# A change to a kernel

A Trainium2 kernel in raw Bass. Each change is traced through the code before it is run; then its result is given, and at the end why.

## The inputs

From the reference program:

~~~python
kernel_name = 'mk_pixart_seq_d1_seqx_r2_338e10'
~~~

The reference program's inputs, by name, type and shape:

~~~text
x: float32 [1, 4096, 512]
ctx_1024: float32 [1, 3202, 512]
cond_1024: float32 [1, 512]
L0_xcond_Wq: float32 [512, 512]
L0_xcond_bq: float32 [512]
L0_xcond_Wkv: float32 [512, 1024]
L0_xcond_bkv: float32 [1024]
L0_xcond_Wp: float32 [512, 512]
L0_xcond_bp: float32 [512]
L0_xcond_Wss_q: float32 [512, 1024]
L0_xcond_bss_q: float32 [1024]
L0_xcond_Wss_kv: float32 [512, 1024]
L0_xcond_bss_kv: float32 [1024]
~~~

## The kernel

This version passes the check below. Parts that the changes do not touch are left out, as marked.

~~~python
from contextlib import ExitStack
import concourse.bass as bass
from concourse import mybir
P = 128
F32 = mybir.dt.float32
I32 = mybir.dt.int32
ALU = mybir.AluOpType
ACT = mybir.ActivationFunctionType
AX_X = mybir.AxisListType.X
AX_XY = mybir.AxisListType.XY
RMAX = bass.bass_isa.ReduceOp.max
ds = bass.ds
# ... lines 13 to 16 left out
def cross_attention(nc, x, ctx, cond, Wq, bq, Wkv, bkv, Wp, bp, Wss_q, bss_q, Wss_kv, bss_kv, out):
    _, LQ, H = x.shape
    LKV = ctx.shape[1]
    DH = H // NH
    FT = H // P
    HG = P // DH
    NG = NH // HG
    QB = 512
    HB = QB // 2
    NB = LQ // QB
    TPB = QB // P
    NT = LKV // P
    TAIL = LKV - NT * P
    CT = 5
    NC = NT // CT
    KB = -(-LKV // QB)
    RING = 3
    PR = 5
    ADDS = NT - 1
    UNITS = NG * NB
    SCALE = float(DH) ** -0.5
    LT = P + TAIL
    assert DH == 32 and HG == 4 and NG == 4 and TAIL * HG <= 32 and NT % PR == 0 and NT % CT == 0
    assert LKV - (KB - 1) * QB == LT and KB == NB - 1 and KB % 2 == 1 and NT == 25
# ... lines 41 to 58 left out
    def rows_of(h):
        return slice(h * DH, (h + 1) * DH)
    def halves_of(half):
        return slice(half * HB, (half + 1) * HB)
    def attention():
        with ExitStack() as st:
            def sb(name, shape, dt=F32):
                return st.enter_context(nc.sbuf_tensor(name, shape, dt))
            def sem(name):
                return st.enter_context(nc.semaphore(name))
# ... lines 69 to 74 left out
            ks = sb("ks", [P, NT * P])
            vg = sb("vg", [P, NT, P])
# ... lines 77 to 86 left out
            ones = sb("ones", [P, DH])
# ... lines 88 to 99 left out
            s_max = sb("s_max", [P, NG])
            g_max = sb("g_max", [P, NG])
            shift = sb("shift", [P, NG])
            shift_t = sb("shift_t", [P, 1])
            p_tail = sb("p_tail", [P, QB])
            l_sb = sb("l_sb", [P, QB])
            r_sb = sb("r_sb", [P, QB])
            l_blk = sb("l_blk", [P, QB * NH // P])
            l_t = sb("l_t", [P, 2, QB * NH // P])
            l_a = sb("l_a", [P, QB * NH // P])
            l_c = sb("l_c", [P, QB * NH // P])
            r_blk = sb("r_blk", [P, QB * NH // P])
            l_tops = sb("l_tops", [P, 2, NB + 1])
            l_top = sb("l_top", [P, 2])
            l_ok = sb("l_ok", [P, 3])
            o_all = sb("o_all", [P, NG, QB])
            arena = sb("arena", [P, 14 * W])
            def part(i):
# ... lines 118 to 125 stand in the diff
            y_sb = part(11).rearrange("p (j f) -> p j f", j=TPB)
            wkv = arena[:, 0:2 * W].rearrange("p (t n) -> p t n", t=FT)
            wss_kv = arena[:, 2 * W:4 * W].rearrange("p (t n) -> p t n", t=FT)
            wss_q = arena[:, 4 * W:6 * W].rearrange("p (t n) -> p t n", t=FT)
            ct = [part(6 + i).rearrange("p (t q) -> p t q", t=FT) for i in range(2)]
            cin = [part(8 + i).rearrange("p (j f) -> p j f", j=TPB) for i in range(2)]
            k_st = [part(10 + i).rearrange("p (t q) -> p t q", t=FT) for i in range(2)]
            v_st = [part(12 + i).rearrange("p (j f) -> p j f", j=TPB) for i in range(2)]
            bank = st.enter_context(nc.psum_tensor("bank", [P, 8, 512], F32))
            consts = sem("consts")
            fills = sem("fills")
            cond_in = sem("cond_in")
            bss_in = sem("bss_in")
            bp_in = sem("bp_in")
            bias_in = sem("bias_in")
            wss_in = [sem(f"wss_in{i}") for i in range(2)]
            wkv_in = [sem(f"wkv_in{i}") for i in range(2)]
            wq_in = sem("wq_in")
# ... lines 144 to 163 left out
            v_out = [sem(f"v_out{i}") for i in range(2)]
# ... lines 165 to 167 left out
            e_done = sem("e_done")
            pv_done = sem("pv_done")
            p_added = sem("p_added")
            job_done = sem("job_done")
            job_taken = sem("job_taken")
# ... lines 173 to 189 left out
            SEQ = [("c", 0), ("c", 1), ("x", 0)] + [("c", c) for c in range(2, KB)]
# ... lines 191 to 204 left out
            V_JOBS = 2 + 2 + TPB * (KB - 1) + 2
            OUT_CUTS = (0, 176, 344, QB)
            def schedule():
# ... lines 208 to 221 left out
                            if b > 0:
                                jobs.extend(("y", b - 1, 0, i) for i in range(2))
                        else:
                            if b > 0:
                                jobs.append(("y", b - 1, g, 0))
                            jobs.append(("l", u - 1))
                            if b > 0:
                                jobs.extend(("y", b - 1, g, i) for i in (1, 2))
                            if b + 1 < NB:
                                jobs.extend(("q", b + 1, g - 1, i) for i in range(2))
                        jobs.append(("o", u))
                jobs.append(("l", UNITS - 1))
                return {job: n for n, job in enumerate(jobs)}
            JOB = schedule()
            def o_bank(u):
                return 6 + u % 2
            def side_bank(u):
# ... lines 239 to 248 stand in the diff
                return slice(i * HB, (i + 1) * HB) if j == 0 else slice(OUT_CUTS[i], OUT_CUTS[i + 1])
            def y_last(b, j):
                return JOB["y", b, j, 1 if j == 0 else 2]
            x_items = 2 * NT + 1
            x_kt = kt[:, 0, 0:HG * TAIL]
            x_vt = vt[0:TAIL * HG, 0, :]
            x_qs = [qs[:, i, :] for i in range(2)]
            x_tail = [p_tail[0:TAIL * HG, :], qs[0:TAIL * HG, 2, :]]
            x_o = o_all[:, 0, :]
            x_blk = ones_blk[0:TAIL * HG, :, :]
            x_zero = shift[:, 0:1]
            m_row = r_sb
            row_tail = kt[:, 1, 0:HG * TAIL]
            row1 = bv_b[:, 0:P]
            m_part = ss_row[:, 0, 0:3 * HG * TPB].rearrange("p (a b) -> p a b", b=3)
            m_col = ss_row[:, 1, 0:HG * TPB]
            l_all = bss_b[:, :, :].rearrange("p a b -> p (a b)")
            r_all = xt[:, 0, :]
            x_ring, x_ops, x_lps = bank[:, 0:2 * RING, :], bank[:, 6, :], bank[:, 7, :]
            e_o = [part(i).rearrange("p (g q) -> p g q", g=NG) for i in (0, 1)]
            e_r = [part(i).rearrange("p (g q) -> p g q", g=NG) for i in (2, 3)]
            e_on = [part(i).rearrange("p (g q) -> p g q", g=NG) for i in (4, 5)]
            e_x = [part(i).rearrange("p (j f) -> p j f", j=TPB) for i in (6, 7)]
            e_y = [part(i).rearrange("p (j f) -> p j f", j=TPB) for i in (8, 9)]
# ... lines 273 to 304 left out
            class Unit:
                def __init__(self, G, half, par):
                    self.G, self.par = G, par
                    self.b = 2 * half + par
                    self.u = G * NB + self.b
                    self.use = G * (NB // 2) + half
            def scores_done(U, n):
                return U.u * x_items + n + 1
            def units(eng):
                with eng.Fori(0, NG) as g:
                    with eng.Fori(0, NB // 2) as half:
                        for par in range(2):
                            yield g, Unit(g, half, par)
# ... lines 318 to 321 left out
            def exact_sync(sp):
# ... lines 323 to 325 left out
                def load_keys(g):
# ... lines 327 to 332 left out
                    for h in range(HG):
                        sp.dma_start(x_kt[rows_of(h), h * TAIL:(h + 1) * TAIL],
                                     k_dram[ds(g * P + h * DH, DH), NT * P:LKV]).then_inc(x_tail_in, 16)
                        sp.dma_start(x_vt[TAIL * h:TAIL * (h + 1), h * DH:(h + 1) * DH],
                                     v_dram[NT * P:LKV, ds(g * P + h * DH, DH)]).then_inc(x_tail_in, 16)
# ... lines 338 to 344 left out
                with sp.Fori(0, NG) as g:
                    load_keys(g)
                    with sp.Fori(0, NB // 2) as half:
                        for par in range(2):
                            U = Unit(g, half, par)
# ... lines 350 to 352 left out
                sp.wait_ge(x_o_out, START + 16 * UNITS)
                sp.wait_ge(x_l_out, START + 16 * UNITS)
# ... lines 355 to 358 left out
                for i, par, b in exact_blocks(sp):
# ... lines 360 to 362 left out
                    for j in range(HG):
                        src = r_dram[:, cols].rearrange("(g j) q -> j g q", j=HG)[j:j + 1, :, :]
                        sp.dma_start(e_r[par][rows_of(j), :, :], src.broadcast_to([DH, NG, QB])).then_inc(x_or_in[par], 16)
# ... lines 366 to 390 left out
            def exact_tensor(pe):
                def scores(U, t, first=False):
                    if not first:
                        pe.wait_ge(x_e_done, U.u * x_items + 2 * t - 1)
                    for h in range(HG):
                        n, i = divmod(2 * t * 2 + h, 2)
                        mm = nc.tensor.matmul(x_ring[:, 2 * (n % RING) + i, :], ks[rows_of(h), t * P:(t + 1) * P],
                                              x_qs[U.par][rows_of(h), :], start=True, stop=False)
                    for h in range(HG):
                        n, i = divmod(2 * t * 2 + h, 2)
                        mm = nc.tensor.matmul(x_ring[:, 2 * (n % RING) + i, :], row1[rows_of(h), :],
                                              m_row[rows_of(h), :], start=False, stop=True)
# ... lines 403 to 410 left out
                def weigh(U, t):
                    pe.wait_ge(x_e_done, scores_done(U, 2 * t + 1))
                    if t == 0:
                        pe.wait_ge(x_o_taken, START + U.u)
                    for h in range(HG):
                        mm = nc.tensor.matmul(x_ops[rows_of(h), :], vg[:, t, rows_of(h)], pt[t % PR][:, h, :],
                                              start=(t == 0), stop=False, skip_group_check=True)
                    mm.then_inc(x_pv_done, 1)
                def weigh_tail(U):
                    pe.wait_ge(x_e_done, scores_done(U, x_items - 1))
                    nc.tensor.matmul(x_ops[:, :], x_vt, x_tail[U.par], start=False, stop=True,
                                     skip_group_check=True).then_inc(x_o_ready, 1)
                def denominators(U):
                    pe.wait_ge(x_l_taken, START + U.u)
                    pe.wait_ge(x_p_added, START + ADDS * (U.u + 1))
                    for h in range(HG):
                        nc.tensor.matmul(x_lps[rows_of(h), :], ones[:, :], acc[U.par][:, h, :],
                                         start=True, stop=False, skip_group_check=True)
                    nc.tensor.matmul(x_lps[:, :], x_blk.rearrange("p h d -> p (h d)"), x_tail[U.par], start=False, stop=True,
                                     skip_group_check=True).then_inc(x_l_ready, 1)
                def row_maxima(U):
# ... lines 432 to 436 left out
                    chunks = [slice(c * 512, min((c + 1) * 512, NT * P)) for c in range((NT * P + 511) // 512)]
                    for hs in range(HG * TPB):
                        h, sub = divmod(hs, TPB)
                        rows = rows_of(h)
                        q = x_qs[U.par][rows, sub * P:(sub + 1) * P]
                        for part in range(3):
                            pe.wait_ge(x_rows_taken, START + 3 * (HG * TPB * v + hs) + part - 2)
                            if part < 2:
                                for c in range(3 * part, 3 * part + 3):
# ... lines 446 to 460 left out
                for g, U in units(pe):
                    row_maxima(U)
                    scores(U, 0, True)
                    for t in range(NT):
                        if t < NT - 1:
# ... lines 466 to 468 left out
                        weigh(U, t)
                    weigh_tail(U)
                    denominators(U)
                for i, par, b in exact_blocks(pe):
                    pe.wait_ge(x_on_ready, START + b + 1)
                    for j in range(TPB):
                        pe.wait_ge(x_y_ready, START + TPB * (b - 2) + j + 1)
                        for g in range(NG):
                            mm = nc.tensor.matmul(bank[:, TPB * par + j, :], e_on[par][:, g, j * P:(j + 1) * P],
                                                  wp[:, g, :], start=(g == 0), stop=(g == NG - 1))
                        mm.then_inc(x_y_done, 1)
            def exact_scalar(act):
                act.wait_ge(x_consts, 4 + 2 * HG)
                for g, U in units(act):
                    for t in range(NT):
                        act.wait_ge(x_pv_done, START + NT * U.u + t - PR + 1)
                        if t < PR:
                            act.wait_ge(x_p_added, START + ADDS * (U.u - 1) + add_of(t + NT - PR))
                        else:
                            act.wait_ge(x_p_added, START + ADDS * U.u + add_of(t - PR))
                        for pair in range(2):
# ... lines 490 to 492 left out
                            nc.scalar.activation(pt[t % PR][:, 2 * pair:2 * pair + 2, :], x_ring[:, first:first + 2, :],
# ... lines 494 to 510 left out
            def exact_vector(dve):
                def row_maxima(U):
                    v = U.u
                    for hs in range(HG * TPB):
                        for part in range(3):
                            dve.wait_ge(x_rows_ready, 3 * (HG * TPB * v + hs) + part + 1)
                            src = x_ops[:, 0:P + TAIL] if part == 2 else \
                                x_ring[:, 3 * part:3 * part + 3, :].rearrange("p b n -> p (b n)")
                            nc.vector.reduce_max(m_part[:, hs, part:part + 1], src, AX_X).then_inc(x_rows_taken, 1)
# ... lines 520 to 527 left out
                for g, U in units(dve):
                    row_maxima(U)
                    sums = (acc[U.par], acc2)
                    for t in [1] + list(range(3, NT)):
                        k = add_of(t)
# ... lines 533 to 535 left out
                        elif k == 2:
                            dve.wait_ge(x_p_added, START + ADDS * U.u)
                        else:
                            dve.wait_ge(x_p_added, START + ADDS * U.u + k - 2)
                        a = sums[(k - 1) % 2]
                        nc.vector.tensor_tensor(a[:, :, :], (pt[t - 1] if k <= 2 else a)[:, :, :],
                                                pt[t % PR][:, :, :], ALU.add).then_inc(x_p_added, 1)
                    dve.wait_ge(x_p_added, START + ADDS * U.u + ADDS - 1)
                    nc.vector.tensor_tensor(sums[0][:, :, :], sums[0][:, :, :], acc2[:, :, :],
                                            ALU.add).then_inc(x_p_added, 1)
# ... lines 546 to 551 left out
                def add_residual(i, par, b):
                    dve.wait_ge(x_res_in[par], 16 * (i + 1))
                    dve.wait_ge(x_y_out[par], START + 16 * i)
                    nc.vector.tensor_tensor(e_x[par], e_x[par], bp_b[:, :].unsqueeze(1).broadcast_to([P, TPB, H]),
                                            ALU.add).then_inc(x_biased, 1)
                    dve.wait_ge(x_biased, b + 1)
                    for j in range(TPB):
                        dve.wait_ge(x_y_done, START + TPB * b + j + 1)
                        nc.vector.tensor_tensor(e_y[par][:, j, :], bank[:, TPB * par + j, :], e_x[par][:, j, :],
                                                ALU.add).then_inc(x_y_ready, 1)
# ... lines 562 to 570 left out
            with nc.Block() as block:
                @block.sync
                def _(sp):
                    def load_ctx(c):
                        if c >= 2:
                            sp.wait_ge(t_ready, FT * (seq_of(c - 2) + 1))
                        full = 1 if c == KB - 1 else TPB
                        sp.dma_start(cin[c % 2][:, 0:full, :], ctx2[c * QB:c * QB + full * P, :]
                                     .rearrange("(j p) f -> p j f", p=P)).then_inc(c_in[c % 2], 16)
                        if c == KB - 1:
                            sp.dma_start(cin[c % 2][0:TAIL, 1, :], ctx2[NT * P:LKV, :]).then_inc(c_in[c % 2], 16)
# ... lines 582 to 588 left out
                    def store_k(c):
                        n = QB if c < KB - 1 else LT
# ... lines 591 to 593 left out
                    def store_v(c):
                        full = TPB if c < KB - 1 else 1
                        sp.wait_ge(v_taken, v_before(seq_of(c)) + (TPB if c < KB - 1 else 2))
                        sp.dma_start(v_dram[c * QB:c * QB + full * P, :].rearrange("(j p) f -> p j f", p=P),
                                     v_st[c % 2][:, 0:full, :]).then_inc(v_out[c % 2], 16)
                        if c == KB - 1:
                            for q in range(HG):
                                sp.dma_start(v_dram[NT * P:LKV, q * P:(q + 1) * P],
                                             v_st[c % 2][q * DH:q * DH + TAIL, 1, q * P:(q + 1) * P]
                                             ).then_inc(v_out[c % 2], 16)
                    def load_kv(u, c):
                        if u > 0:
                            sp.wait_ge(pv_done, NT * (u - 1) + CT * (c + 1))
# ... lines 607 to 611 left out
                    def stored(c):
                        for par in range(2):
                            n = (c + 2 - par) // 2
                            sp.wait_ge(k_out[par], 16 * n)
                            sp.wait_ge(v_out[par], 16 * (n + (HG if c == KB - 1 and par == c % 2 else 0)))
# ... lines 617 to 651 left out
                    def load_r(b, heads):
# ... lines 653 to 656 left out
                        for h in range(HG):
                            src = r_dram[0:heads, b * QB:(b + 1) * QB].rearrange("(g j) q -> j g q", j=HG)[h:h + 1, :, :]
                            sp.dma_start(r_b[rows_of(h), 0:groups, :],
# ... lines 660 to 675 left out
                    for half in range(2):
                        sp.dma_start(wkv[:, :, half * H:(half + 1) * H],
                                     Wkv[:, half * H:(half + 1) * H].rearrange("(t p) n -> p t n", p=P)
                                     ).then_inc(wkv_in[half], 16)
# ... lines 680 to 694 left out
                    for c in range(2, KB):
                        if c + 2 < KB:
# ... lines 697 to 711 left out
                    stored(KB - 1)
                    load_kv(0, 4)
                    sp.wait_ge(consts, 5)
                    for g in range(NG):
                        for h in range(HG):
                            row = g * DH + h * TAIL
                            sp.dma_start(vt[row:row + TAIL, g, rows_of(h)],
                                         v_dram[NT * P:LKV, g * P + h * DH:g * P + (h + 1) * DH]).then_inc(vt_in, 16)
                    for b in range(NB):
                        for g in range(NG):
                            u = NG * b + g
                            more = u + 1 < UNITS
# ... lines 724 to 801 left out
                def _(pe):
                    def modulation_rows(w, n):
# ... lines 804 to 807 left out
                        for k in range(FT):
                            for c in range(HG):
                                mm = nc.tensor.matmul(bank[rows_of(c), 5 + 2 * (n % 2), 0:HB], silu_w[:, k, :],
                                                      src[:, k, c * HB:(c + 1) * HB], start=(k == 0), stop=(k == FT - 1))
                        mm.then_inc(v_done, 1)
                    def modulation_columns(w, n):
                        pe.wait_ge(v_taken, n)
                        for i in range(2):
                            mm = nc.tensor.matmul(bank[:, 5 + 2 * (n % 2), i:2 * FT:2], ss_row[:, w, i * P:(i + 1) * P],
                                                  ident[:, 0:P:DH], start=True, stop=True)
                        mm.then_inc(v_done, 1)
                    def transposes(s):
# ... lines 820 to 822 left out
                        for f in range(FT):
                            if s > 0:
                                pe.wait_ge(xt_ready, FT * (s - 1) + f + 1)
                            for j in range(TPB if c < KB - 1 else 2):
                                mm = nc.tensor.transpose(bank[:, f, j * P:(j + 1) * P], src[:, j, f * P:(f + 1) * P],
                                                         ident[:, :])
                            mm.then_inc(t_ready, 1)
                    def keys_or_queries(s, m):
# ... lines 831 to 834 left out
                        width = LT if kind == "c" and c == KB - 1 else QB
# ... lines 836 to 842 left out
                        for k in range(FT):
                            if m == 0:
                                pe.wait_ge(xt_ready, FT * s + k + 1)
                            mm = nc.tensor.matmul(bank[:, 4 + 2 * (n % 2), 0:width], w[:, k, m * P:(m + 1) * P],
                                                  src[:, k, 0:width], start=(k == 0), stop=(k == FT - 1))
                        mm.then_inc(kq_done, 1)
                    def values(s, j):
# ... lines 850 to 854 left out
                        for k in range(FT):
                            mm = nc.tensor.matmul(bank[:, 5 + 2 * (n % 2), :], ct[c % 2][:, k, j * P:(j + 1) * P],
                                                  wkv[:, k, H:2 * H], start=(k == 0), stop=(k == FT - 1))
                        mm.then_inc(v_done, 1)
                    def value_tail(s):
# ... lines 860 to 862 left out
                        for k in range(FT):
                            for q in range(HG):
                                mm = nc.tensor.matmul(bank[q * DH:q * DH + TAIL, 5 + 2 * (n % 2), 0:P],
                                                      ct[c % 2][:, k, P:LT], wkv[:, k, H + q * P:H + (q + 1) * P],
                                                      start=(k == 0), stop=(k == FT - 1), skip_group_check=True)
                        mm.then_inc(v_done, 1)
                    def sample():
                        pe.wait_ge(xt_ready, FT * (SAMPLE_AFTER + 2))
                        pe.wait_ge(kq_taken, kq_before(SAMPLE_AFTER) + FT)
                        for m in range(NG):
                            for h in range(HG):
                                mm = nc.tensor.matmul(bank[:, h, m * P:(m + 1) * P], k_st[0][rows_of(h), m, 0:P],
                                                      qs[rows_of(h), m, 0:P], start=True, stop=True)
# ... lines 876 to 881 left out
                    for s in range(N_SEQ):
                        kind, c = SEQ[s]
                        for i in range(FT):
# ... lines 885 to 887 left out
                            if kind == "c" and (c < KB - 1 or i == 0):
                                values(s, i)
                            if kind == "c" and c == KB - 1 and i == 1:
# ... lines 891 to 899 left out
                    def scores(u, t):
# ... lines 901 to 911 left out
                        for pair in range(2):
# ... lines 913 to 915 left out
                            for side in range(2):
                                out = slice(side * P // 2, (side + 1) * P // 2)
                                keys = slice(t * P + side * P // 2, t * P + (side + 1) * P // 2)
                                for h in (2 * pair, 2 * pair + 1):
                                    mm = nc.tensor.matmul(bank[out, 2 * (i % RING) + h % 2, :], ks[rows_of(h), keys],
                                                          qs[rows_of(h), g, :], start=True, stop=True)
                            mm.then_inc(s_ready, 1)
                    def weigh(u, t):
                        pe.wait_ge(e_done, items(u) + 2 * t + 2)
                        if t == 0 and u == 0:
                            pe.wait_ge(kq_taken, KQ_JOBS)
                        if t == 0 and u > 0:
                            pe.wait_ge(job_taken, JOB["o", u - 1])
                        for h in range(HG):
                            mm = nc.tensor.matmul(bank[rows_of(h), o_bank(u), :], vg[:, t, rows_of(h)],
                                                  pt[t % PR][:, h, :], start=(t == 0), stop=False, skip_group_check=True)
                        mm.then_inc(pv_done, 1)
                    def weigh_tail(u, half):
                        b, g = divmod(u, NG)
                        cols = halves_of(half)
                        pe.wait_ge(job_taken, JOB["p", b] + 1)
                        if u == 0:
                            pe.wait_ge(vt_in, 16 * NH)
                        for h in range(HG):
                            mm = nc.tensor.matmul(bank[rows_of(h), o_bank(u), cols], vt[:, g, rows_of(h)],
                                                  p_tail[:, cols], start=False, stop=True, skip_group_check=True)
                        if half == 1:
                            mm.then_inc(job_done, 1)
                    def free(job):
                        if JOB[job] > 0:
                            pe.wait_ge(job_taken, JOB[job])
                        else:
                            pe.wait_ge(v_taken, V_JOBS)
                    def project_queries(u, b, m, half, k):
                        job = ("q", b, m, half)
                        if k == 0:
                            free(job)
                        for c in range(HG):
                            col = m * P + c * DH
                            mm = nc.tensor.matmul(bank[rows_of(c), side_bank(u), halves_of(half)], wq[:, k, col:col + DH],
                                                  xt[:, k, halves_of(half)], start=(k == 0), stop=(k == FT - 1),
                                                  skip_group_check=True)
                        if k == FT - 1:
                            mm.then_inc(job_done, 1)
# ... lines 960 to 972 stand in the diff
                        free(("x", b, f))
                        if f == 0:
                            pe.wait_ge(x_ready, b)
                        for j in range(TPB):
                            mm = nc.tensor.transpose(bank[:, side_bank(u), j * P:(j + 1) * P],
                                                     xin[:, j, f * P:(f + 1) * P], ident[:, :])
                        mm.then_inc(job_done, 1)
                    def tail_scores(u, b):
                        free(("p", b))
                        if b == 0:
                            pe.wait_ge(kt_ready, HG)
                        for g in range(NG):
                            mm = nc.tensor.matmul(bank[rows_of(g), side_bank(u), :], kt[:, g, :], qs[:, g, :],
                                                  start=True, stop=True, skip_group_check=True)
                        mm.then_inc(job_done, 1)
                    def output(u, b, j, i, k):
                        job = ("y", b, j, i)
# ... lines 990 to 995 left out
                        for c in range(HG):
                            row = j * P + c * DH
                            mm = nc.tensor.matmul(bank[rows_of(c), side_bank(u), cols], on[:, k, row:row + DH],
                                                  wp[:, k, cols], start=(k == 0), stop=(k == NG - 1),
                                                  skip_group_check=True)
                        if k == NG - 1:
                            mm.then_inc(job_done, 1)
                    def first_side(u, b, t):
                        if b > 0:
                            if t < 4:
                                project_queries(u, b, 3, 0, t)
                            if 4 <= t < 6:
                                denominators(u, u - 1, t - 4)
                            if 6 <= t < 10:
                                project_queries(u, b, 3, 1, t - 6)
                            if 16 <= t < 20:
                                output(u, b - 1, 0, 0, t - 16)
                            if 20 <= t < 24:
                                output(u, b - 1, 0, 1, t - 20)
                        if b + 1 < NB and t in (10, 12, 13, 14):
# ... lines 1016 to 1023 stand in the diff
                                output(u, b - 1, g, 0, t)
                            if 6 <= t < 10:
                                output(u, b - 1, g, 1, t - 6)
                            if 10 <= t < 14:
                                output(u, b - 1, g, 2, t - 10)
                        if 4 <= t < 6:
                            denominators(u, u - 1, t - 4)
                        if b + 1 < NB:
                            if 14 <= t < 18:
# ... lines 1033 to 1040 stand in the diff
                        b, g = divmod(u, NG)
                        for t in range(NT):
                            if t + 1 < NT:
# ... lines 1044 to 1054 stand in the diff
                            mm = nc.tensor.matmul(bank[:, j, :], on[:, k, j * P:(j + 1) * P], wp[:, k, :],
                                                  start=(k == 0), stop=(k == NG - 1), skip_group_check=True)
                        if NG - 1 in groups:
                            mm.then_inc(part_done, 1)
                    pe.wait_ge(on_ready, last + 1)
# ... lines 1060 to 1066 stand in the diff
                                         start=True, stop=False, skip_group_check=True)
                    for h in range(HG):
                        mm = nc.tensor.matmul(bank[rows_of(h), side_bank(UNITS), :], ones_blk[:, h, :], p_tail[:, :],
                                              start=False, stop=True, skip_group_check=True)
                    mm.then_inc(job_done, 1)
                    for j in range(2, TPB):
                        last_output(j, range(NG - 1))
                    pe.wait_ge(on_ready, last + 2)
                    for j in range(TPB):
                        last_output(j, [NG - 1])
                    pe.wait_ge(range_step, 3)
                    pe.wait_ge(job_taken, JOB["l", UNITS - 1] + 1)
                    nc.tensor.matmul(bank[0:1, 7, 0:1], l_ok[:, 2:3], ones[:, 0:1], start=True, stop=True
                                     ).then_inc(flag_sum, 1)
                    with again(pe):
                        exact_tensor(pe)
                @block.scalar
                def _(act):
                    act.wait_ge(cond_in, 16)
                    nc.scalar.activation(silu_e[:, :], cond_c[:, :], ACT.Exp, scale=-1.0).then_inc(silu_step, 1)
                    for w, bias in ((1, bss_kv), (0, bss_q)):
                        for c in range(HG):
                            act.dma_start(bss_b[rows_of(c), w, :],
# ... lines 1090 to 1097 left out
                    def modulate(s):
# ... lines 1099 to 1101 left out
                        width = QB if c < KB - 1 else 2 * P
                        if s == 0 or kind == "x":
                            act.wait_ge(v_taken, 2 if w == 1 else v_before(1))
                        for f in range(FT):
                            act.wait_ge(t_ready, FT * s + f + 1)
                            nc.scalar.activation(dst[:, f, 0:width], bank[:, f, 0:width], ACT.Identity,
                                                 scale=mod[:, w, f:f + 1],
                                                 bias=mod[:, w, FT + f:FT + f + 1]).then_inc(xt_ready, 1)
                    def take_keys_or_queries(s, m):
                        kind, c = SEQ[s]
                        n = kq_before(s) + m
                        width = LT if kind == "c" and c == KB - 1 else QB
# ... lines 1114 to 1122 left out
                        nc.scalar.activation(dst, bank[:, 4 + 2 * (n % 2), 0:width], ACT.Identity,
# ... lines 1124 to 1128 left out
                            if i == 1 and s + 1 < N_SEQ:
                                modulate(s + 1)
                        if s == 5:
                            act.wait_ge(group_max, 1)
                            nc.scalar.activation(shift[:, :], g_max[:, :], ACT.Copy, scale=-SCALE).then_inc(shift_ready, 1)
                            act.wait_ge(consts, 7)
                            for g in range(NG):
                                rows = slice(g * DH, g * DH + HG * TAIL)
                                nc.scalar.activation(shift_t[rows, :], g_max[rows, g:g + 1], ACT.Copy,
                                                     scale=-SCALE).then_inc(shift_ready, 1)
                    act.wait_ge(kq_taken, KQ_JOBS)
                    for h in range(HG):
                        nc.scalar.activation(kt[rows_of(h), :, h * TAIL:(h + 1) * TAIL],
                                             k_st[(KB - 1) % 2][rows_of(h), :, P:LT], ACT.Copy).then_inc(kt_ready, 1)
                    act.wait_ge(shift_ready, 1 + NG)
                    def weights(u, t):
                        b, g = divmod(u, NG)
# ... lines 1146 to 1154 stand in the diff
                            act.wait_ge(s_ready, n + 1)
                            nc.scalar.activation(pt[t % PR][:, 2 * pair:2 * pair + 2, :], bank[:, first:first + 2, :],
                                                 ACT.Exp, scale=SCALE, bias=shift[:, g:g + 1]).then_inc(e_done, 1)
                    def finished(job):
                        act.wait_ge(job_done, JOB[job] + 1)
                    def take_queries(u, b, m, half):
                        finished(("q", b, m, half))
                        act.wait_ge(q_out[m], 16 * b)
                        nc.scalar.activation(qs[:, m, halves_of(half)], bank[:, side_bank(u), halves_of(half)],
                                             ACT.Identity, bias=bq_c[:, m:m + 1]).then_inc(job_taken, 1)
                    def take_denominators(u, of):
                        finished(("l", of))
                        if of > 0:
                            act.wait_ge(l_out, 16 * of)
                        nc.scalar.activation(l_sb[:, :], bank[:, side_bank(u), :], ACT.Copy).then_inc(job_taken, 1)
                    def take_tail(u, b):
                        finished(("p", b))
                        if b > 0:
                            act.wait_ge(pt_out, 16 * NG * b)
                        nc.scalar.activation(p_tail[:, :], bank[:, side_bank(u), :], ACT.Exp, scale=SCALE,
                                             bias=shift_t[:, :]).then_inc(job_taken, 1)
                    def modulate_queries(u, b, f):
                        finished(("x", b, f))
                        nc.scalar.activation(xt[:, f, :], bank[:, side_bank(u), :], ACT.Identity,
                                             scale=mod[:, 0, f:f + 1], bias=mod[:, 0, FT + f:FT + f + 1]
                                             ).then_inc(job_taken, 1)
                    def take_output(u, b, j, i):
# ... lines 1182 to 1184 left out
                        nc.scalar.activation(y_sb[:, j, y_cols(j, i)], bank[:, side_bank(u), y_cols(j, i)], ACT.Copy
                                             ).then_inc(job_taken, 1)
                    def take_sums(u):
# ... lines 1188 to 1191 left out
                        nc.scalar.activation(o_all[:, g, :], bank[:, o_bank(u), :], ACT.Copy).then_inc(job_taken, 1)
                    for u in range(UNITS):
                        b, g = divmod(u, NG)
                        for t in range(NT):
# ... lines 1196 to 1228 left out
                    take_sums(UNITS - 1)
                    take_denominators(UNITS, UNITS - 1)
# ... lines 1231 to 1233 left out
                def _(dve):
                    nc.vector.memset(ones[:, :], 1.0).then_inc(fills, 1)
# ... lines 1236 to 1259 left out
                    def prepare(s):
                        kind, c = SEQ[s]
                        src = xin if kind == "x" else cin[c % 2]
                        tiles = range(TPB) if kind == "x" or c < KB - 1 else range(2)
                        if kind == "x":
                            dve.wait_ge(x_in, 16)
                        else:
                            dve.wait_ge(c_in[c % 2], 16 * (c // 2 + 1) + (16 if c == KB - 1 else 0))
# ... lines 1268 to 1273 left out
                    def modulation_row(w, n):
                        dve.wait_ge(bss_in, 16 * 2 * HG)
                        dve.wait_ge(v_done, n + 1)
                        nc.vector.tensor_tensor(ss_row[:, w, :], bank[:, 5 + 2 * (n % 2), 0:HB], bss_b[:, w, :], ALU.add
                                                ).then_inc(v_taken, 1)
                    def modulation(w, n):
                        dve.wait_ge(v_done, n + 1)
                        src = bank[:, 5 + 2 * (n % 2), 0:2 * FT]
                        nc.vector.tensor_scalar_add(mod[:, w, 0:FT], src[:, 0:FT], 1.0)
                        nc.vector.tensor_copy(mod[:, w, FT:2 * FT], src[:, FT:2 * FT]).then_inc(v_taken, 1)
                    def take_values(s):
                        c = SEQ[s][1]
                        if c >= 2:
                            dve.wait_ge(v_out[c % 2], 16 * (c // 2))
                        for j in range(TPB if c < KB - 1 else 1):
                            n = v_before(s) + j
                            dve.wait_ge(v_done, n + 1)
                            nc.vector.tensor_tensor(v_st[c % 2][:, j, :], bank[:, 5 + 2 * (n % 2), :], bv_b[:, :],
                                                    ALU.add).then_inc(v_taken, 1)
                        if c == KB - 1:
                            n = v_before(s) + 1
                            dve.wait_ge(v_done, n + 1)
                            for q in range(HG):
                                rows, cols = slice(q * DH, q * DH + TAIL), slice(q * P, (q + 1) * P)
                                i = nc.vector.tensor_tensor(v_st[c % 2][rows, 1, cols], bank[rows, 5 + 2 * (n % 2), 0:P],
                                                            bv_b[rows, cols], ALU.add)
                            i.then_inc(v_taken, 1)
                    def sample_maxima():
                        dve.wait_ge(sample_done, 1)
                        for m in range(NG):
                            nc.vector.tensor_reduce(s_max[:, m:m + 1], bank[:, 0:HG, m * P:(m + 1) * P], op=ALU.max,
# ... lines 1305 to 1330 left out
                    def invert(b, heads):
# ... lines 1332 to 1335 left out
                        nc.vector.tensor_tensor(l_a[rows, :], l_blk[rows, :], l_t[rows, 0, :], ALU.add).then_inc(l_step, 1)
                        dve.wait_ge(l_step, 4 * b + 1)
                        nc.vector.tensor_tensor(l_c[rows, :], l_a[rows, :], l_t[rows, 1, :], ALU.add).then_inc(l_step, 1)
# ... lines 1339 to 1350 left out
                    def add_bias(b):
# ... lines 1352 to 1357 left out
                        nc.vector.tensor_tensor(rows[:, :, :], rows[:, :, :], bp_b[:, :].unsqueeze(1).broadcast_to([P, TPB, H]),
                                                ALU.add).then_inc(xy_ready, 1)
                    def add_residual(b, j):
                        dve.wait_ge(job_taken, y_last(b, j) + 1)
                        dve.wait_ge(xy_ready, b + 1)
                        nc.vector.tensor_tensor(y_sb[:, j, :], y_sb[:, j, :], xy[:, j, :], ALU.add).then_inc(y_added, 1)
# ... lines 1364 to 1371 left out
                    def later_side(b, g, t):
# ... lines 1373 to 1381 left out
                                if t == 17 + TPB:
                                    i.then_inc(stat_step, 1)
                            if t == 18 + TPB:
                                deviation(range(TPB), N_SEQ + 1 + b)
                        if b + 2 < NB and g == 2:
                            if t == 18:
                                dve.wait_ge(rstd_ready, N_SEQ + 2 + b)
                            if 18 <= t < 18 + TPB:
                                i = normalise(xin, t - 18)
                                if t == 17 + TPB:
                                    i.then_inc(x_ready, 1)
                        if b == NB - 1 and g == NG - 1:
                            if t == 10:
                                invert(b, NH - HG)
                            if t == 15:
                                divide(b, NG - 1)
                        if b == NB - 1 and g == 2 and t == 10:
# ... lines 1399 to 1416 stand in the diff
                            if g == 0:
# ... lines 1418 to 1427 stand in the diff
                    dve.wait_ge(r_done, NB + 1)
                    nc.vector.tensor_tensor(on[:, NG - 1, :], o_all[:, NG - 1, :], r_sb[:, :], ALU.mult
                                            ).then_inc(on_ready, 1)
                    dve.wait_ge(xy_ready, NB)
                    for j in range(TPB):
                        dve.wait_ge(y_out[j], 16 * (NB - 1))
                    rest = (NG - 1) * HG * P // NH
                    nc.vector.reduce_max(l_tops[:, 0, NB:NB + 1], l_sb[:, :], AX_X).then_inc(l_step, 1)
                    nc.vector.reduce_max(l_tops[:, 1, NB:NB + 1], r_sb[:, :], AX_X).then_inc(l_step, 1)
                    nc.vector.tensor_copy(l_tops[rest:P, :, last:last + 1], l_tops[rest:P, :, 0:1]).then_inc(l_step, 1)
                    dve.wait_ge(l_step, 4 * NB + 3)
                    nc.vector.tensor_reduce(l_top[:, :], l_tops[:, :, :], op=ALU.max, axis=AX_X).then_inc(range_step, 1)
                    dve.wait_ge(range_step, 1)
                    nc.vector.tensor_scalar(l_ok[:, 0:1], l_top[:, 0:1], SHIFT_OK_SUM, None, ALU.is_lt)
                    nc.vector.tensor_scalar(l_ok[:, 1:2], l_top[:, 1:2], SHIFT_OK_RECIP, None, ALU.is_lt
                                            ).then_inc(range_step, 1)
                    dve.wait_ge(range_step, 2)
                    nc.vector.tensor_tensor(l_ok[:, 2:3], l_ok[:, 0:1], l_ok[:, 1:2], ALU.mult).then_inc(range_step, 1)
                    for j in range(TPB):
                        dve.wait_ge(part_done, j + 1)
                        nc.vector.tensor_tensor(y_sb[:, j, :], bank[:, j, :], xin[:, j, :], ALU.add).then_inc(y_added, 1)
                    dve.wait_ge(flag_sum, 1)
                    nc.vector.tensor_scalar(flag[:, :], bank[0:1, 7, 0:1], P - 0.5, None, ALU.is_lt).then_inc(flag_ready, 1)
# ... lines 1451 to 1472 left out
~~~

## The check

Each version is built for the chip and then run in the instruction-level simulator with its race detector on. The run must end, and the outputs must be finite and agree with the reference within bounds. A version can fail by a data race, a semaphore race, a deadlock, NaN or inf, wrong values, a read of memory that it has not written, or a refusal by the build. The simulator fills memory that was never written with NaN and refuses most reads of bytes that still belong to an earlier tile. The race detector takes semaphore waits and drains, with what follows from them, as order. Queue order serves between TensorE's matmuls and transposes, except in the row-tile case below; on another engine it does not order a compute instruction's write after an earlier compute instruction's read, whatever the distance. It also counts as data races, when nothing orders them, two engines on one PSUM bank and 32-partition quadrant, reads included; two matmuls from different row tiles of one tiling mode into one bank and quadrant; and two Pool instructions in which different Q7 cores both read or both write the same 16 partitions, the cores being counted from each operand's start partition. A wait on an engine's compute instruction covers its earlier compute instructions. Most reads of SBUF or PSUM bytes last written under another tensor's name are refused, padding included.

## Change 1, to the kernel above

~~~diff
--- before.py
+++ after.py
@@ -118,8 +118,7 @@
                 return arena[:, i * W:(i + 1) * W]
             pt = [part(i).rearrange("p (h q) -> p h q", h=HG) for i in range(PR)]
             acc = [part(5 + i).rearrange("p (h q) -> p h q", h=HG) for i in range(2)]
-            odd = [part(i).rearrange("p (h q) -> p h q", h=HG) for i in (7, 12)]
-            acc2 = odd[0]
+            acc2 = part(7).rearrange("p (h q) -> p h q", h=HG)
             on = part(8).rearrange("p (g q) -> p g q", g=NG)
             r_b = part(9).rearrange("p (g q) -> p g q", g=NG)
             xy = part(10).rearrange("p (j f) -> p j f", j=TPB)
@@ -239,10 +238,6 @@
                 return 7 - u % 2
             def add_of(t):
                 return max(t - 1, 1) if t < 2 or t > 3 else 2
-            def apart(u):
-                return u < UNITS - 1
-            def added(u):
-                return sum(ADDS - apart(v) for v in range(u))
             def items(u):
                 return 2 * NT * u
             def y_cols(j, i):
@@ -960,13 +955,11 @@
                     def denominators(u, of, half):
                         if half == 0:
                             free(("l", of))
-                            pe.wait_ge(p_added, added(of + 1))
-                        sums = (acc[of % 2], odd[of % 2]) if apart(of) else (acc[of % 2],)
-                        for a in sums:
-                            for h in range(HG):
-                                mm = nc.tensor.matmul(bank[rows_of(h), side_bank(u), halves_of(half)], ones[:, :],
-                                                      a[:, h, halves_of(half)], start=(a is sums[0]), stop=(a is sums[-1]),
-                                                      skip_group_check=True)
+                            pe.wait_ge(p_added, ADDS * (of + 1))
+                        for h in range(HG):
+                            mm = nc.tensor.matmul(bank[rows_of(h), side_bank(u), halves_of(half)], ones[:, :],
+                                                  acc[of % 2][:, h, halves_of(half)], start=True, stop=True,
+                                                  skip_group_check=True)
                         if half == 1:
                             mm.then_inc(job_done, 1)
                     def turn_queries(u, b, f):
@@ -1016,8 +1009,6 @@
                             turn_queries(u, b + 1, max(t - 11, 0))
                         if t == 11:
                             tail_scores(u, b)
-                        if t in (15, 24):
-                            weigh_tail(u, t // 24)
                     def later_side(u, b, g, t):
                         if b > 0:
                             if t < 4:
@@ -1033,8 +1024,6 @@
                                 project_queries(u, b + 1, g - 1, 0, t - 14)
                             if 18 <= t < 22:
                                 project_queries(u, b + 1, g - 1, 1, t - 18)
-                        if t in (22, 24):
-                            weigh_tail(u, t // 24)
                     pe.wait_ge(fills, 1)
                     scores(0, 0)
                     for u in range(UNITS):
@@ -1044,11 +1033,16 @@
                                 scores(u, t + 1)
                             elif u + 1 < UNITS:
                                 scores(u + 1, 0)
-                            weigh(u, t)
+                            if t == 0:
+                                weigh(u, t)
                             if g == 0:
                                 first_side(u, b, t)
                             else:
                                 later_side(u, b, g, t)
+                            if t > 0:
+                                weigh(u, t)
+                            if t in ((15, 24) if g == 0 else (22, 24)):
+                                weigh_tail(u, t // 24)
                     last = NB - 1
                     def last_output(j, groups):
                         for k in groups:
@@ -1060,7 +1054,7 @@
                     for j in range(2):
                         last_output(j, range(NG - 1))
                     free(("l", UNITS - 1))
-                    pe.wait_ge(p_added, added(UNITS))
+                    pe.wait_ge(p_added, ADDS * UNITS)
                     pe.wait_ge(consts, 9)
                     for h in range(HG):
                         nc.tensor.matmul(bank[rows_of(h), side_bank(UNITS), :], ones[:, :], acc[(UNITS - 1) % 2][:, h, :],
@@ -1146,9 +1140,9 @@
                         if NT * u + t - PR >= 0:
                             act.wait_ge(pv_done, NT * u + t - PR + 1)
                             if t < PR:
-                                act.wait_ge(p_added, added(u - 1) + add_of(t + NT - PR))
+                                act.wait_ge(p_added, ADDS * (u - 1) + add_of(t + NT - PR))
                             else:
-                                act.wait_ge(p_added, added(u) + add_of(t - PR))
+                                act.wait_ge(p_added, ADDS * u + add_of(t - PR))
                         for pair in range(2):
                             n = items(u) + 2 * t + pair
                             first = 2 * (n % RING)
@@ -1399,18 +1393,16 @@
                             add_bias(b)
                     for u in range(UNITS):
                         b, g = divmod(u, NG)
-                        sums = (acc[u % 2], odd[u % 2])
+                        sums = (acc[u % 2], acc2)
                         for t in [1] + list(range(3, NT)):
                             k = add_of(t)
                             dve.wait_ge(e_done, items(u) + 2 * t + 2)
                             if k == 1 and u >= 2:
                                 dve.wait_ge(job_done, JOB["l", u - 2] + 1)
-                            if k == 2 and u == 1:
-                                dve.wait_ge(v_out[0], 16 * ((KB + 1) // 2 + HG))
-                            if k == 2 and u >= 2:
-                                dve.wait_ge(p_added, added(u - 1))
+                            if k == 2 and u > 0:
+                                dve.wait_ge(p_added, ADDS * u)
                             if k > 2:
-                                dve.wait_ge(p_added, added(u) + k - 2)
+                                dve.wait_ge(p_added, ADDS * u + k - 2)
                             a = sums[(k - 1) % 2]
                             nc.vector.tensor_tensor(a[:, :, :], (pt[t - 1] if k <= 2 else a)[:, :, :], pt[t % PR][:, :, :],
                                                     ALU.add).then_inc(p_added, 1)
@@ -1418,10 +1410,9 @@
                                 first_side(b, t)
                             else:
                                 later_side(b, g, t)
-                        if not apart(u):
-                            dve.wait_ge(p_added, added(u) + ADDS - 1)
-                            nc.vector.tensor_tensor(sums[0][:, :, :], sums[0][:, :, :], sums[1][:, :, :], ALU.add
-                                                    ).then_inc(p_added, 1)
+                        dve.wait_ge(p_added, ADDS * u + ADDS - 1)
+                        nc.vector.tensor_tensor(sums[0][:, :, :], sums[0][:, :, :], acc2[:, :, :], ALU.add
+                                                ).then_inc(p_added, 1)
                     last = NB - 1
                     dve.wait_ge(job_taken, JOB["l", UNITS - 1] + 1)
                     nc.vector.reciprocal(r_sb[:, :], l_sb[:, :]).then_inc(r_done, 1)
~~~

### Trace

1. Hunks in order.
 - Names: `odd` (parts 7 and 12) goes; `acc2` is now `part(7)` directly.
 - Helpers: `apart` and `added` go.
 - `denominators`: waits `p_added >= ADDS * (of + 1)`, four matmuls from `acc[of % 2]`, one pass with `start=True, stop=True`.
 - `first_side` and `later_side`: lose `weigh_tail`.
 - PE loop: `weigh(u, t)` for t > 0 moves behind the side work; `weigh_tail` follows it at 15/24 or 22/24.
 - Last denominators: wait `ADDS * UNITS`.
 - `weights` on ScalarE: thresholds use `ADDS`.
 - VectorE add loop: `sums = (acc[u % 2], acc2)`, the `v_out[0]` wait goes, k == 2 waits `ADDS * u`, and the joining add runs in every unit.

2. Count of `p_added`. NT = 25 and ADDS = 24. The loop `[1] + list(range(3, NT))` makes 1 + 22 = 23 increments; the joining add makes the 24th. Unit 0 ends at 24, unit 1 at 48, unit u at 24(u+1), the last at 24·UNITS. `add_of(1)` = 1, `add_of(3)` = 2, `add_of(4)` = 3, `add_of(24)` = 23, so k numbers the increments inside a unit. Every printed threshold uses this base.

3. VectorE order inside a unit. k = 1 writes `acc` from `pt[0]` and `pt[1]`; k = 2 writes `acc2` from `pt[2]` and `pt[3]`. k = 3 updates `acc` and waits 24u + 1, which k = 1 gives. k = 4 updates `acc2` and waits 24u + 2. k = 23 updates `acc` and waits 24u + 21. The joining add waits `ADDS * u + ADDS - 1` = 24u + 23, so both partial sums are complete. No read-after-write rests on queue order.

4. Is the single `acc2` overwritten too early? Unit u's k = 2 replaces bytes that the joining add of unit u-1 reads. The line `if k == 2 and u > 0: dve.wait_ge(p_added, ADDS * u)` covers it: for u = 1 it waits 24, the joining add's own increment; for u = 5 it waits 120. PE no longer reads `acc2` at all, so there is no reader on another engine.

5. Does `acc` have its guard? PE reads `acc[u % 2]` for unit u-2 in `denominators(u - 1, u - 2, ...)`, at t = 4 and 5 of unit u-1. The k == 1 write in unit u waits `job_done >= JOB["l", u - 2] + 1`, raised by the last of those matmuls. PE itself had waited for 24(u-1), so the old joining add's write is ordered too. The next unit's k = 1 uses the other `acc`.

6. First use of the arena parts. `part(7)` is `ct[1]` in the prologue. Unit 0's k = 2 waits `e_done >= 8`; that exp waited on `s_ready` from scores that PE issued after its prologue matmuls, which complete in program order by the Trainium skill's TensorE page. The prologue's reads of `ct[1]` are therefore over, and its ScalarE writes preceded those reads. The removed `v_out[0]` wait guarded `part(12)`, which is `v_st[0]`: the store's source had to be read before `odd[1]` overwrote it. The add loop no longer writes `part(12)`, so the wait has nothing left to guard there.

7. Reuse of `pt` by ScalarE. At u = 1, t = 0 the threshold is 0 + `add_of(20)` = 19, the add that reads `pt[20 % 5]`. At u = 1, t = 4 it is `add_of(24)` = 23. At u = 1, t = 5 it is 24 + `add_of(0)` = 25, which is k = 1 of unit 1. At t = 7 it is 24 + 2, and that add reads `pt[2]`. At t = 24 it is 24 + `add_of(19)` = 42. The paired `pv_done` wait covers the PE reader. Each threshold names the right add.

8. PE denominators. At u = 1, t = 4, PE waits `p_added >= 24`, so the joined `acc[0]` is visible, and the single-pass flags replace an accumulation over two sums. Each half writes its own 256 columns; the half-1 `start=True` clears bits but not half-0 data, and nothing adds to half 0 afterwards. All four heads use full K = 128 operands, so there is no new row tile.

9. Could the joining add deadlock with that wait? It comes after VectorE's side step t = 24 of unit u-1, later than the former last add. PE waits for it at t = 4 of unit u, with scores issued through (u, 5) and weighs through (u, 3). VectorE needs `e_done` of (u-1, 24), long available. Any job before ("l", u-1) must already be taken because `free(("l", of))` waits for it, so a wait of VectorE on such a job cannot close a cycle. Some side lines of VectorE are left out, but their jobs from earlier units are of that kind.

10. Could moving `weigh` behind the side work deadlock? At step t, PE has issued scores through t + 1 and weighs through t - 1. ScalarE's `weights(u, t + 1)` needs `pv_done` only through t + 1 - PR = t - 4, so ScalarE can reach and take the jobs that `free` waits on. Those takes were already needed with scores issued to the same depth. The exact step of each take stands in left-out ScalarE lines. At t = 0 `weigh` still precedes the side work. At a unit's end, `weigh(u, 24)` comes before `scores(u + 1, 1)`, with `scores(u + 1, 0)` already issued as before.

11. Job numbering and accumulation. In unit u the ("o", u) increment still comes after every other side increment: at g == 0 output ends at t = 23, and at g > 0 the queries end at t = 21; `weigh_tail(u, 1)` runs at t = 24. So `job_done` still counts in `JOB` order. In `o_bank(u)`, `weigh` at t = 0 has `start=True`, t = 15 or 22 adds the half-0 tail, later weighs add all columns, and t = 24 adds before the half-1 tail. `weigh_tail` at 15 follows `tail_scores` at 11, and `take_tail` is awaited through `JOB["p", b] + 1`.

12. PSUM sharing from the reorder. Side work writes `side_bank(u)` = 7 - u % 2 and weighs write 6 + u % 2, always the other bank. Before unit u's weigh at t = 0, `job_taken >= JOB["o", u - 1]` clears the former side bank. The old o bank becomes the side bank only after `free` of the first job, which needs ("o", u-1) taken.

13. Last unit. PE waits `p_added >= ADDS * UNITS` before reading `acc[(UNITS - 1) % 2]`; the joining add supplies that value. In the exact path, `acc2` has the same bytes as `odd[0]` had, and its printed counts already include a joining add.

14. Weighing: no fault appears in the printed lines. The riskiest new access is the k == 2 overwrite of the shared `acc2`, closed by `dve.wait_ge(p_added, ADDS * u)`. The remaining doubt is a deadlock through left-out ScalarE or VectorE side steps, which step 9 and step 10 make unlikely. The forecast is a pass.

Verdict before the run: it passes the check (chance of passing: 90 in 100).

### Result

The version passed the check. It also gave the right result on a Trainium2 chip.

## Why change 1 passed

A near version failed with a data race:

~~~text
PsumBankConflict: PSUM bank conflict (core 0): Activation READ(bank) and the earlier PE WRITE(bank) both use PSUM bank 6, partitions 0-31, and nothing orders them: the earlier instruction is PE instruction #749 and engine Activation is only synchronized with PE instructions through #748.
Prior Instruction I-2361 :  PE Matmult wait:S[e_done]>=50 out=[dt.float32@bank_set+3072:[[4096, 32], [1, 512]]] in=[dt.float32@arena_set+8192:[[28672, 128], [1, 512]], dt.float32@vg_set+3072:[[3200, 128], [1, 32]]] start_tensor_calc=False stop_tensor_calc=False tile_size=(128, 32) tile_position=(0, 0) 
[cut]
~~~

From that version to this one:

~~~diff
--- before.py
+++ after.py
@@ -1010,6 +1010,4 @@
                         if t == 11:
                             tail_scores(u, b)
-                        if t in (15, 24):
-                            weigh_tail(u, t // 24)
                     def later_side(u, b, g, t):
                         if b > 0:
@@ -1027,6 +1025,4 @@
                             if 18 <= t < 22:
                                 project_queries(u, b + 1, g - 1, 1, t - 18)
-                        if t in (22, 24):
-                            weigh_tail(u, t // 24)
                     pe.wait_ge(fills, 1)
                     scores(0, 0)
@@ -1038,9 +1034,14 @@
                             elif u + 1 < UNITS:
                                 scores(u + 1, 0)
+                            if t == 0:
+                                weigh(u, t)
                             if g == 0:
                                 first_side(u, b, t)
                             else:
                                 later_side(u, b, g, t)
-                            weigh(u, t)
+                            if t > 0:
+                                weigh(u, t)
+                            if t in ((15, 24) if g == 0 else (22, 24)):
+                                weigh_tail(u, t // 24)
                     last = NB - 1
                     def last_output(j, groups):
~~~

The easiest place to break is the end of a unit. The half-1 call of `weigh_tail` raises `job_done` for ("o", u), and `take_sums(u)` then copies `bank[:, o_bank(u), :]`. That increment covers only PE instructions issued up to it, so `weigh(u, 24)` must come earlier. Here `if t > 0: weigh(u, t)` stands before `weigh_tail(u, t // 24)`, which keeps this true. In the original kernel `weigh(u, t)` stood before the side call.

The near version called `weigh_tail` inside `first_side` and `later_side`, with `weigh(u, t)` after them. Its message names a matmul waiting `e_done>=50`, reading `vg_set+3072` (t = 24, since 24·128 = 3072) and writing `bank_set+3072` (bank 6, since 3072/512 = 6). This is unit 0, head 0 of `weigh(0, 24)`. Activation is ordered only through #748, and this matmul is #749: likely the first one after the tail's increment. The message names the reading engine, Activation, but the part shown does not give its instruction; it is likely `take_sums(0)`, whose wait is left out.

The rule comes from the message and the PSUM page: an engine reading a bank and quadrant must be ordered after PE's write there. The line `if t == 0: weigh(u, t)` is not what the message shows; moving it alone was not run.

The trace in hindsight. The forecast was right. Step 11 decided it: it placed the t = 24 weigh before the half-1 tail and the ("o", u) increment last. It stopped short of saying that this increment releases ScalarE's read of the bank, and step 14 named `acc2` as the riskiest access, while the near version broke at the weigh and tail order. Steps 9 and 10 rested partly on left-out ScalarE and VectorE lines; the completed run settles their deadlock doubt for this version.

To carry over. When matmuls are moved past other work in an accumulation into one PSUM bank, check that the increment releasing the reader is still on or after the last matmul that writes the bank.
